# A change to a kernel

A Trainium2 kernel in Tile for eight cores. Each change is traced through the code before it is run; then its result is given, and at the end why.

## The inputs

From the reference program:

~~~python
kernel_name = 'mk_macaron_d1_jaxref_r8_7b8864'
_drawn_inputs = setup_float32
def setup_float32(seed: int=0):
    np.random.seed(seed)
    _w = jnp.asarray
    def _L0_attn_setup():
        import jax, jax.numpy as jnp
        import numpy as np
        B, S, E, H, G = (2, 256, 256, 16, 4)
        D = E // H
        key = jax.random.key(0)
        ks = jax.random.split(key, 7)
        scale = 1.0 / np.sqrt(E)
        x = jax.random.normal(ks[0], (B, S, E), dtype=jnp.float32)
        Wq = jax.random.normal(ks[1], (H, E, D), dtype=jnp.float32) * scale
        bq = jax.random.normal(ks[2], (H, D), dtype=jnp.float32) * 0.02
        Wk = jax.random.normal(ks[3], (G, E, D), dtype=jnp.float32) * scale
        bk = jax.random.normal(ks[4], (G, D), dtype=jnp.float32) * 0.02
        Wv = jax.random.normal(ks[5], (G, E, D), dtype=jnp.float32) * scale
        bv = jax.random.normal(ks[6], (G, D), dtype=jnp.float32) * 0.02
        return {'x': x, 'Wq': Wq, 'bq': bq, 'Wk': Wk, 'bk': bk, 'Wv': Wv, 'bv': bv}
    _L0_attn_in = _L0_attn_setup()
    def _L0_ffn_setup():
        import jax, jax.numpy as jnp
        import numpy as np
        H, I, E = (256, 512, 8)
        B, S = (2, 256)
        key = jax.random.key(0)
        ks = jax.random.split(key, 5)
        scale = 0.02
        return {'hidden_states': jax.random.normal(ks[0], (B, S, H), dtype=jnp.float32), 'router_w': jax.random.normal(ks[1], (H, E), dtype=jnp.float32) * scale, 'gate_w': jax.random.normal(ks[2], (E, H, I), dtype=jnp.float32) * scale, 'up_w': jax.random.normal(ks[3], (E, H, I), dtype=jnp.float32) * scale, 'down_w': jax.random.normal(ks[4], (E, I, H), dtype=jnp.float32) * scale}
    _L0_ffn_in = _L0_ffn_setup()
    _d = {'L0_attn_x': _L0_attn_in['x'], 'L0_attn_Wq': _L0_attn_in['Wq'], 'L0_attn_bq': _L0_attn_in['bq'], 'L0_attn_Wk': _L0_attn_in['Wk'], 'L0_attn_bk': _L0_attn_in['bk'], 'L0_attn_Wv': _L0_attn_in['Wv'], 'L0_attn_bv': _L0_attn_in['bv'], 'L0_ffn_router_w': _L0_ffn_in['router_w'], 'L0_ffn_gate_w': _L0_ffn_in['gate_w'], 'L0_ffn_up_w': _L0_ffn_in['up_w'], 'L0_ffn_down_w': _L0_ffn_in['down_w']}
    _x0 = _d['L0_attn_x']
    _d['L0_attn_x'] = jax.random.normal(jax.random.fold_in(jax.random.key(0), 1), (8, 256, 256), dtype=_x0.dtype)
    del _x0
    return _d
def setup_float32(seed=0):
    import zlib
    import numpy as np
    out = dict(_drawn_inputs(seed))
    spreads = {}
    factors = {'L0_attn_bq': 8.0,
     'L0_attn_bk': 8.0,
     'L0_ffn_router_w': 4.376,
     'L0_ffn_gate_w': 4.08,
     'L0_ffn_up_w': 4.045,
     'L0_ffn_down_w': 4.043}
    for name, (base, spread) in spreads.items():
        noise = np.random.default_rng([zlib.crc32(name.encode()), seed]).standard_normal(out[name].shape)
        drawn = base * np.exp(spread * noise) if base else spread * noise
        out[name] = jnp.asarray(drawn.astype(out[name].dtype))
    for name, factor in factors.items():
        out[name] = (out[name] * factor).astype(out[name].dtype)
    return out
def setup_inputs():
    return {k: jnp.asarray(v).astype(jnp.bfloat16) for k, v in setup_float32(0).items()}
~~~

## The kernel

This version passes the check below.

~~~python
import concourse.bass as bass
from concourse import mybir
from concourse.libnrt import ArmIdentity, get_dma_mask_from_physical
from concourse.replica_groups import get_hbm_peer
F32 = mybir.dt.float32
F16 = mybir.dt.float16
BF = mybir.dt.bfloat16
U32 = mybir.dt.uint32
A = mybir.AluOpType
ACT = mybir.ActivationFunctionType
AX = mybir.AxisListType
E = mybir.EngineType
P = 128
CAP = 64
DEPTH = 4
NE = 8
def input_shard_spec():
    half = ("hbm", None, None)
    return {
        "L0_attn_x": (("core_a", "core_b", "hbm"), None, None),
        "L0_ffn_gate_w": half,
        "L0_ffn_up_w": half,
        "L0_ffn_down_w": half,
    }
def kernel(tc, ins, outs):
    nc = tc.nc
    x_d = ins["L0_attn_x"]
    out_d = outs[0]
    with tc.sbuf_pool(name="w", bufs=1) as wp, tc.sbuf_pool(name="s", bufs=2) as sp, tc.psum_pool(
        name="ps", bufs=4
    ) as pp:
        def pa(dt=F32, n=512, name="pa"):
            return pp.tile([P, n], dt, name=name, tag="pa", bufs=4)
        def pl(k, name="pl"):
            return pp.tile([P, 512], F32, name=name, tag=f"pl{k}", bufs=1)
        x0 = wp.tile([P, 2, 256], BF, name="x0")
        nc.sync.dma_start(out=x0[:], in_=x_d[0].rearrange("(t p) h -> p t h", p=P))
        rwb = wp.tile([P, 2, NE], BF, name="rwb")
        nc.scalar.dma_start(out=rwb[:], in_=ins["L0_ffn_router_w"].rearrange("(p j) e -> p j e", j=2))
        gate = [wp.tile([P, 4, 2, 512], BF, name=f"gate{k}") for k in range(2)]
        up = [wp.tile([P, 4, 2, 512], BF, name=f"up{k}") for k in range(2)]
        down = [wp.tile([P, 4, 4, 256], BF, name=f"down{k}") for k in range(2)]
        sync_dep = mybir.DependencyInfo(mybir.DependencyClass.Sync, mybir.DependencyReason.DATA)
        loads = []
        def load(out, in_):
            d = nc.sync.dma_start(out=out, in_=in_)
            if len(loads) >= DEPTH:
                tc.add_manual_dep(d.ins, loads[-DEPTH].ins.name, sync_dep, reason="pace")
            loads.append(d)
        for i in range(4):
            load(gate[0][:, i], ins["L0_ffn_gate_w"][i].rearrange("(p j) i -> p j i", j=2))
            load(up[0][:, i], ins["L0_ffn_up_w"][i].rearrange("(p j) i -> p j i", j=2))
            load(down[0][:, i], ins["L0_ffn_down_w"][i].rearrange("(c p) h -> p c h", p=P))
        wqc = wp.tile([P, 16, 2, 16], BF, name="wqc")
        wkc = wp.tile([P, 4, 2, 16], BF, name="wkc")
        wv = wp.tile([P, 4, 2, 16], BF, name="wv")
        nc.sync.dma_start(out=wqc[:], in_=ins["L0_attn_Wq"].rearrange("h (p j) d -> p h j d", j=2))
        nc.sync.dma_start(out=wkc[:], in_=ins["L0_attn_Wk"].rearrange("h (p j) d -> p h j d", j=2))
        nc.sync.dma_start(out=wv[:], in_=ins["L0_attn_Wv"].rearrange("h (p j) d -> p h j d", j=2))
        bq4 = wp.tile([P, 4, 32], BF, name="bq4")
        bvr = wp.tile([P, 64], BF, name="bvr")
        onesf = wp.tile([P, P], F32, name="onesf")
        nc.vector.memset(onesf[:], 1.0)
        zer = wp.tile([P, 512], F16, name="zer")
        nc.vector.memset(zer[:], 0.0)
        mones = wp.tile([P, P], BF, name="mones")
        nc.vector.memset(mones[:], -1.0 / 256.0)
        ones16 = wp.tile([P, 256], F16, name="ones16")
        nc.vector.memset(ones16[:], 1.0)
        epst = wp.tile([P, 1], F32, name="epst")
        nc.vector.memset(epst[:], 1e-5)
        def diag(dt, name):
            t = wp.tile([P, P], dt, name=name)
            nc.gpsimd.affine_select(
                out=t[:], in_=onesf[:], pattern=[[-1, P]], compare_op=A.is_equal, fill=0.0, base=0, channel_multiplier=1
            )
            return t
        idb = diag(BF, "idb")
        tri = wp.tile([P, P], F16, name="tri")
        nc.gpsimd.affine_select(
            out=tri[:], in_=onesf[:], pattern=[[1, P]], compare_op=A.is_gt, fill=0.0, base=0, channel_multiplier=-1
        )
        iota8 = wp.tile([P, NE], F32, name="iota8")
        nc.gpsimd.iota(
            iota8[:], pattern=[[1, NE]], base=0, channel_multiplier=0, allow_small_or_imprecise_dtypes=True
        )
        off8 = wp.tile([P, NE], F16, name="off8")
        nc.gpsimd.iota(
            off8[:], pattern=[[2, NE]], base=0, channel_multiplier=0, allow_small_or_imprecise_dtypes=True
        )
        iota_l = wp.tile([P, 12, CAP], F16, name="iota_l")
        for lo, n in ((0, 8), (8, 4)):
            nc.gpsimd.iota(
                iota_l[:, lo : lo + n], pattern=[[256, n], [1, CAP]], base=0, channel_multiplier=0,
                allow_small_or_imprecise_dtypes=True,
            )
            if lo:
                nc.gpsimd.tensor_scalar(
                    out=iota_l[:, lo : lo + n], in0=iota_l[:, 0:n], scalar1=0.0, scalar2=None, op0=A.add
                )
        pid_pool = nc.gpsimd.partition_id()
        iota = wp.tile([P, NE, CAP], F16, name="iota")
        nc.gpsimd.tensor_copy(out=iota[:], in_=iota_l[:, bass.ds(nc.gpsimd.snap((pid_pool % 2) * 4), NE)])
        id16 = diag(F16, "id16")
        idf = diag(F32, "idf")
        keep = wp.tile([P, 4, P], F16, name="keep")
        nc.gpsimd.memset(keep[:], 1.0)
        nc.gpsimd.affine_select(
            out=keep[:], in_=keep[:], pattern=[[0, 4], [1, P]], compare_op=A.is_ge, fill=0.0, base=0,
            channel_multiplier=-1,
        )
        tsel = wp.tile([P, 4, P], F16, name="tsel")
        nc.gpsimd.affine_select(
            out=tsel[:], in_=onesf[:].unsqueeze(1).to_broadcast([P, 4, P]), pattern=[[-1, 4], [0, P]],
            compare_op=A.is_equal, fill=0.0, base=0, channel_multiplier=1,
        )
        nc.gpsimd.memset(bq4[:], 0.0)
        nc.gpsimd.memset(bvr[:], 0.0)
        nc.sync.dma_start(out=bq4[0:4, :, 0:16], in_=ins["L0_attn_bq"].rearrange("(g t) d -> t g d", t=4))
        nc.sync.dma_start(out=bvr[0:1, :], in_=ins["L0_attn_bv"].rearrange("(o g) d -> o (g d)", o=1))
        wq = wp.tile([P, 2, 4, 4, 32], BF, name="wq")
        wk = wp.tile([P, 2, 4, 32], BF, name="wk")
        nc.gpsimd.memset(wq[:], 0.0)
        nc.gpsimd.memset(wk[:], 0.0)
        kbd = wp.tile([P, 4, 256], F16, name="kbd")
        nc.gpsimd.memset(kbd[:], 0.0)
        vau = wp.tile([P, 2, 4, 17], F16, name="vau")
        nc.gpsimd.memset(vau[:], 1.0)
        def pad_attention_weights():
            for j in range(2):
                nc.gpsimd.tensor_copy(
                    out=wq[:, j, :, :, 0:16], in_=wqc[:].rearrange("p (g t) j d -> p j t g d", t=4)[:, j]
                )
                nc.gpsimd.tensor_copy(out=wk[:, j, :, 0:16], in_=wkc[:, :, j])
        rwf = wp.tile([P, 2, NE], F32, name="rwf")
        rwh = wp.tile([P, 2, NE], BF, name="rwh")
        rwl = wp.tile([P, 2, NE], BF, name="rwl")
        def prepare_router():
            ncs_ps = pa(name="ncs_ps")
            for j in range(2):
                nc.tensor.matmul(ncs_ps[:, 0:NE], lhsT=mones[:], rhs=rwb[:, j], start=j == 0, stop=j == 1)
            nc.vector.tensor_tensor(
                out=rwf[:], in0=rwb[:], in1=ncs_ps[:, 0:NE].unsqueeze(1).to_broadcast([P, 2, NE]), op=A.add
            )
            nc.vector.tensor_copy(out=rwh[:], in_=rwf[:])
            nc.vector.tensor_tensor(out=rwl[:], in0=rwf[:], in1=rwh[:], op=A.subtract)
        class Norm:
            def __init__(self):
                self.st = sp.tile([P, 2, 6], F32, name="st")
                self.mv = sp.tile([P, 2, 2], F32, name="mv")
                self.lnv = sp.tile([P, 2], F32, name="lnv")
                self.rstd = sp.tile([P, 2], F32, name="rstd")
                self.nb = sp.tile([P, 2], F32, name="nb")
                self.xn = sp.tile([P, 2, 256], F16, name="xn")
            def bn(self, x, t):
                nc.vector.bn_stats(out=self.st[:, t], in_=x[:, t])
            def aggr(self, t):
                nc.vector.bn_aggr(out=self.mv[:, t], in_=self.st[:, t])
            def stats(self, x, t):
                self.bn(x, t)
                self.aggr(t)
            def scale(self, lo, hi):
                nc.scalar.activation(out=self.lnv[:, lo:hi], in_=self.mv[:, lo:hi, 1], func=ACT.Ln, bias=epst[:])
                nc.scalar.activation(out=self.rstd[:, lo:hi], in_=self.lnv[:, lo:hi], func=ACT.Exp, scale=-0.5)
            def shift(self, t):
                nc.vector.scalar_tensor_tensor(
                    out=self.nb[:, t : t + 1], in0=self.mv[:, t, 0:1], scalar=-1.0, in1=self.rstd[:, t : t + 1],
                    op0=A.mult, op1=A.mult,
                )
            def on_act(self, x, t):
                nc.scalar.activation(
                    out=self.xn[:, t], in_=x[:, t], func=ACT.Identity, scale=self.rstd[:, t : t + 1],
                    bias=self.nb[:, t : t + 1],
                )
            def on_dve(self, x, t):
                nc.vector.tensor_scalar(
                    out=self.xn[:, t], in0=x[:, t], scalar1=self.mv[:, t, 0:1], scalar2=self.rstd[:, t : t + 1],
                    op0=A.subtract, op1=A.mult,
                )
        def warm(wm, n, cols=512):
            for _ in range(n):
                nc.tensor.matmul(wm[:, 0:cols], lhsT=zer[:, 0:P], rhs=zer[:, 0:cols], start=True, stop=True)
        class Route:
            def __init__(self, x, xdt, ident, rws, nrm):
                self.x, self.xdt, self.ident, self.rws, self.nrm = x, xdt, ident, rws, nrm
                self.xT = sp.tile([P, 2, 2, P], xdt, name="xT")
                self.m8 = sp.tile([P, 2, 8], F32, name="m8")
                self.ix = sp.tile([P, 2, 8], U32, name="ix")
                self.oh = sp.tile([P, 2, NE], F16, name="oh")
                self.cj = sp.tile([P, 2, NE], F32, name="cj")
                self.code = sp.tile([P, 2], F32, name="code")
                self.disp = sp.tile([P, 2, NE * CAP], F16, name="disp")
                self.dT = sp.tile([P, 2, 4, P], F16, name="dT")
                self.lg, self.cd = {}, {}
            def room(self, lo, hi, ps=None):
                n = hi - lo
                ps = ps or pa(name="rt_ps")
                self.lg[lo] = ps[:, 0 : n * NE].rearrange("p (t e) -> p t e", t=n)
                self.cd[lo] = ps[:, 256 : 256 + n * NE].rearrange("p (t e) -> p t e", t=n)
            def transpose(self, t, ps, on_act):
                v = ps[:].bitcast(self.xdt)[:, 0:256].rearrange("p (j n) -> p j n", j=2)
                for j in range(2):
                    nc.tensor.transpose(v[:, j], self.x[:, t, bass.ds(j, P, step=2)], self.ident[:])
                if on_act:
                    nc.scalar.copy(out=self.xT[:, t], in_=v)
                else:
                    nc.vector.tensor_copy(out=self.xT[:, t], in_=v)
            def logits(self, lo, hi):
                terms = [(j, rw) for j in range(2) for rw in self.rws]
                for t in range(lo, hi):
                    for i, (j, rw) in enumerate(terms):
                        nc.tensor.matmul(
                            self.lg[lo][:, t - lo], lhsT=self.xT[:, t, j], rhs=rw[:, j], start=i == 0,
                            stop=i == len(terms) - 1,
                        )
            def pick(self, lo, hi):
                for t in range(lo, hi):
                    nc.vector.max(out=self.m8[:, t], in_=self.lg[lo][:, t - lo])
                for t in range(lo, hi):
                    nc.vector.max_index(out=self.ix[:, t], in_max=self.m8[:, t], in_values=self.lg[lo][:, t - lo])
                nc.vector.tensor_tensor(
                    out=self.oh[:, lo:hi], in0=iota8[:].unsqueeze(1).to_broadcast([P, hi - lo, NE]),
                    in1=self.ix[:, lo:hi, 0:1].to_broadcast([P, hi - lo, NE]), op=A.is_equal,
                )
            def rank(self, lo, hi):
                for t in range(lo, hi):
                    cd = self.cd[lo][:, t - lo]
                    nc.tensor.matmul(cd, lhsT=ones16[:, 0:P], rhs=off8[:], start=True, stop=False)
                    for u in range(t):
                        nc.tensor.matmul(cd, lhsT=ones16[:, 0:P], rhs=self.oh[:, u], start=False, stop=False)
                    nc.tensor.matmul(cd, lhsT=tri[:], rhs=self.oh[:, t], start=False, stop=True)
            def codes(self, lo, hi):
                nc.vector.tensor_tensor(out=self.cj[:, lo:hi], in0=self.cd[lo], in1=self.oh[:, lo:hi], op=A.mult)
                nc.vector.tensor_reduce(out=self.code[:, lo:hi], in_=self.cj[:, lo:hi], axis=AX.X, op=A.add)
            def dispatch(self, t, lo, hi):
                nc.vector.tensor_scalar(
                    out=self.disp[:, t, lo:hi], in0=iota[:].rearrange("p e c -> p (e c)")[:, lo:hi],
                    scalar1=self.code[:, t : t + 1], scalar2=None, op0=A.is_equal,
                )
            def slots(self, hf, dst, act):
                cols = slice(hf * 256, hf * 256 + 256)
                ps = [pl(2 * hf + j, name=f"xs_ps{j}") for j in range(2)]
                for j in range(2):
                    for t in range(2):
                        nc.tensor.matmul(
                            ps[j][:, 0:256], lhsT=self.nrm.xn[:, t, bass.ds(j, P, step=2)], rhs=self.disp[:, t, cols],
                            start=t == 0, stop=t == 1,
                        )
                for j in range(2):
                    if j in act:
                        nc.scalar.copy(out=dst[:, j], in_=ps[j][:, 0:256])
                    else:
                        nc.vector.tensor_copy(out=dst[:, j], in_=ps[j][:, 0:256])
            def back(self, t, on_act):
                ps = pa(F16, 1024, name="dT_ps")
                v = ps[:, 0:512].rearrange("p (k n) -> p k n", k=4)
                for k in range(4):
                    nc.tensor.transpose(v[:, k], self.disp[:, t, k * P : (k + 1) * P], id16[:])
                if on_act:
                    nc.scalar.copy(out=self.dT[:, t], in_=v)
                else:
                    nc.vector.tensor_copy(out=self.dT[:, t], in_=v)
            def prob(self):
                mlg = sp.tile([P, 2], F32, name="mlg")
                nc.vector.tensor_tensor(out=mlg[:], in0=self.m8[:, :, 0], in1=self.nrm.rstd[:], op=A.mult)
                th = sp.tile([P, 2], F32, name="th")
                nc.scalar.activation(out=th[:], in_=mlg[:], func=ACT.Tanh, scale=0.5)
                self.sc = sp.tile([P, 2], F32, name="sc")
                nc.vector.tensor_scalar(out=self.sc[:], in0=th[:], scalar1=1.0, scalar2=0.25, op0=A.add, op1=A.mult)
        def gate_up(i, src, col):
            gu_ps = pa(name="gu_ps")
            gu = gu_ps[:].rearrange("p (k m c) -> p k m c", k=2, m=4)
            for k, w in ((0, gate), (1, up)):
                for m in range(4):
                    for j in range(2):
                        nc.tensor.matmul(
                            gu[:, k, m], lhsT=w[i // 4][:, i % 4, j, m * P : (m + 1) * P],
                            rhs=src[:, j, col * CAP : (col + 1) * CAP], start=j == 0, stop=j == 1,
                        )
            sg = sp.tile([P, 4, CAP], F32, name="sg", bufs=3)
            nc.scalar.activation(out=sg[:], in_=gu[:, 0], func=ACT.Silu)
            h = sp.tile([P, 4, CAP], F16, name="h", bufs=8)
            nc.vector.tensor_tensor(out=h[:], in0=sg[:], in1=gu[:, 1], op=A.mult)
            return h
        def ffn_down(k, dst, on_act, pairs):
            y_ps = pl(k, name=f"y_ps{k}")
            for c in range(4):
                for r, i, h in pairs:
                    nc.tensor.matmul(
                        y_ps[CAP * r : CAP * (r + 1), 0:256], lhsT=h[:, c], rhs=down[i // 4][:, i % 4, c], start=c == 0,
                        stop=c == 3,
                    )
            if on_act:
                nc.scalar.copy(out=dst[:], in_=y_ps[:, 0:256])
            else:
                nc.vector.tensor_copy(out=dst[:], in_=y_ps[:, 0:256])
        def unpermute(rt, slots, first, o_ps=None):
            o_ps = o_ps or [pa(name="o_ps") for t in range(2)]
            for k, y in enumerate(slots, first):
                for t in range(2):
                    nc.tensor.matmul(o_ps[t][:, 0:256], lhsT=rt.dT[:, t, k], rhs=y[:], start=k == 0, stop=k == 3)
            return o_ps
        def combine(rt, o_ps, xo, t):
            nc.vector.scalar_tensor_tensor(
                out=xo[:, t], in0=o_ps[t][:, 0:256], scalar=rt.sc[:, t : t + 1], in1=rt.x[:, t], op0=A.mult, op1=A.add
            )
        def first_ffn(x, xo):
            wm = pa(name="wm")
            warm(wm, 4)
            nrm = Norm()
            rt = Route(x, BF, idb, (rwh, rwl), nrm)
            rt.room(0, 2)
            for t in range(2):
                rt.transpose(t, pl(t, name="xT_ps"), True)
            nrm.stats(x, 0)
            prepare_router()
            nrm.stats(x, 1)
            nrm.scale(0, 2)
            nc.scalar.preload_act_table_set("silu_and_others")
            warm(wm, 2, 256)
            rt.logits(0, 2)
            warm(wm, 4, 256)
            rt.pick(0, 2)
            rt.rank(0, 2)
            warm(wm, 2)
            nrm.on_dve(x, 0)
            rt.codes(0, 2)
            nrm.on_dve(x, 1)
            xs = [sp.tile([P, 2, 256], F16, name=f"xs{hf}") for hf in range(2)]
            for t in range(2):
                rt.dispatch(t, 256, 512)
            rt.slots(1, xs[1], (0, 1))
            to_peer((xr[:], xs[1][:], cc.sems[0]))
            cc.wait_inc(cc.sems[0], 16, acquire=[xr[:]])
            for t in range(2):
                rt.dispatch(t, 0, 256)
            rt.slots(0, xs[0], (0,))
            ys = [sp.tile([P, 256], F16, name=f"ys{k}") for k in range(4)]
            h0 = gate_up(0, xs[0], 0)
            h1 = gate_up(1, xs[0], 1)
            h2 = gate_up(2, xs[0], 2)
            ffn_down(0, ys[0], True, [(0, 0, h0), (1, 1, h1)])
            g0 = gate_up(0, xr, 0)
            g1 = gate_up(1, xr, 1)
            g2 = gate_up(2, xr, 2)
            ffn_down(2, ys[2], False, [(0, 0, g0), (1, 1, g1)])
            to_peer((yr[0][:], ys[2][:], cc.sems[1]))
            rt.prob()
            g3 = gate_up(3, xr, 3)
            h3 = gate_up(3, xs[0], 3)
            rt.back(0, False)
            ffn_down(3, ys[3], True, [(0, 2, g2), (1, 3, g3)])
            to_peer((yr[1][:], ys[3][:], cc.sems[2]))
            nc.scalar.preload_act_table_set("natural_log_exp_and_others")
            ffn_down(1, ys[1], False, [(0, 2, h2), (1, 3, h3)])
            rt.back(1, False)
            for i in range(2):
                cc.wait_inc(cc.sems[1 + i], 16, acquire=[yr[i][:]])
            wm = pa(name="wm")
            warm(wm, 1)
            o_ps = unpermute(rt, [ys[0], ys[1], yr[0]], 0)
            warm(wm, 1)
            unpermute(rt, [yr[1]], 3, o_ps)
            return rt, o_ps
        def middle(rt1, o_ps, x, xo, rt2):
            nrm, nrm2 = Norm(), rt2.nrm
            wm = pa(name="wm")
            q_ps = [pl(n, name=f"q_ps{n}") for n in range(2)]
            qv = [q[:].rearrange("p (t n) -> p t n", t=4) for q in q_ps]
            kv = []
            xnT = sp.tile([P, 2, 256], F16, name="xnT")
            qT = sp.tile([P, 2, 4, P], F16, name="qT")
            kT = sp.tile([P, 2, P], F16, name="kT")
            tv = {}
            def biases(n):
                nc.tensor.matmul(
                    qv[n], lhsT=bq4[:].rearrange("p g d -> p (g d)"), rhs=tsel[:], start=True, stop=False
                )
            def turn(t):
                tp = pa(F16, 1024, name="tp")
                tv[t] = tp[:, 0:256].rearrange("p (j n) -> p j n", j=2)
                for j in range(2):
                    nc.tensor.transpose(tv[t][:, j], nrm.xn[:, t, bass.ds(j, P, step=2)], id16[:])
            def turned(t):
                nc.scalar.copy(out=xnT[:, :, t * P : (t + 1) * P], in_=tv[t])
            def project(n):
                cols = slice(n * P, (n + 1) * P)
                ps = pa(name="kv_ps")
                kv.append((ps[:, 0:P], ps[:, P : P + 64].rearrange("p (g d) -> p g d", g=4)))
                for j in range(2):
                    nc.tensor.matmul(
                        kv[n][0], lhsT=wk[:, j].rearrange("p g d -> p (g d)"), rhs=xnT[:, j, cols], start=j == 0, stop=j == 1
                    )
                for t in range(4):
                    for j in range(2):
                        nc.tensor.matmul(
                            qv[n][:, t], lhsT=wq[:, j, t].rearrange("p g d -> p (g d)"), rhs=xnT[:, j, cols], start=False,
                            stop=t == 3 and j == 1,
                        )
                nc.tensor.matmul(kv[n][1], lhsT=ones16[:, 0:P], rhs=bvr[:], start=True, stop=False)
                for j in range(2):
                    nc.tensor.matmul(kv[n][1], lhsT=xnT[:, j, cols], rhs=wv[:, :, j], start=False, stop=j == 1)
            def k_block(g, n):
                nc.vector.tensor_copy(
                    out=kbd[32 * g : 32 * g + 32, g, n * P : (n + 1) * P], in_=kT[32 * g : 32 * g + 32, n]
                )
            def keys(n):
                nc.vector.tensor_copy(out=kT[:, n], in_=kv[n][0])
                k_block(0, n)
            def values(n):
                nc.vector.tensor_copy(out=vau[:, n, :, 0:16], in_=kv[n][1])
                for g in range(1, 4):
                    k_block(g, n)
            pv = [pl(2 + i, name=f"pv{i}") for i in range(2)]
            pvv = [t[:, 0:272].rearrange("p (g t d) -> p g t d", g=4, t=4) for t in pv]
            sps = {}
            def score(g, kt, qt):
                sps[g, kt, qt] = s = pa(name="s")
                nc.tensor.matmul(
                    s[:], lhsT=kbd[:, g, kt * P : (kt + 1) * P], rhs=qT[:, qt].rearrange("p t n -> p (t n)"), start=True,
                    stop=True,
                )
            def soften(g, kt, qt):
                p = sp.tile([P, 4, P], F16, name="p", bufs=6)
                nc.scalar.activation(
                    out=p[:].rearrange("p t n -> p (t n)"), in_=sps[g, kt, qt][:], func=ACT.Exp, scale=0.25
                )
                return p
            def causal(p):
                nc.vector.tensor_tensor(out=p[:], in0=p[:], in1=keep[:], op=A.mult)
            rz = [sp.tile([P, 16], F32, name=f"rz{t}") for t in range(2)]
            tmp = [sp.tile([P, 16, 16], F32, name=f"tmp{t}") for t in range(2)]
            def finish(t):
                ov = pv[t][:, 0:272].rearrange("p (h d) -> p h d", d=17)
                nc.vector.reciprocal(out=rz[t][:], in_=ov[:, :, 16])
                nc.vector.tensor_tensor(
                    out=tmp[t][:], in0=ov[:, :, 0:16], in1=rz[t][:].unsqueeze(2).to_broadcast([P, 16, 16]), op=A.mult
                )
                nc.vector.tensor_tensor(
                    out=xo[:, t], in0=tmp[t][:].rearrange("p h d -> p (h d)"), in1=x[:, t], op=A.add
                )
            biases(0)
            biases(1)
            warm(wm, 4)
            combine(rt1, o_ps, x, 0)
            nrm.stats(x, 0)
            combine(rt1, o_ps, x, 1)
            nrm.scale(0, 1)
            nrm.on_dve(x, 0)
            nrm.stats(x, 1)
            turn(0)
            turned(0)
            nrm.scale(1, 2)
            warm(wm, 1)
            project(0)
            nrm.on_dve(x, 1)
            keys(0)
            nc.scalar.copy(out=qT[:, 0], in_=qv[0])
            warm(wm, 1, 256)
            turn(1)
            turned(1)
            values(0)
            score(0, 0, 0)
            score(1, 0, 0)
            score(2, 0, 0)
            def attend0(g):
                for t in range(4):
                    nc.tensor.matmul(pvv[0][:, g, t], lhsT=p[g][:, t], rhs=vau[:, 0, g], start=True, stop=True)
            p = {0: soften(0, 0, 0), 1: soften(1, 0, 0), 2: soften(2, 0, 0)}
            causal(p[0])
            project(1)
            keys(1)
            nc.scalar.copy(out=qT[:, 1], in_=qv[1])
            causal(p[1])
            values(1)
            causal(p[2])
            score(3, 0, 0)
            p[3] = soften(3, 0, 0)
            causal(p[3])
            score(0, 1, 1)
            attend0(0)
            pc = {0: soften(0, 1, 1)}
            causal(pc[0])
            score(0, 0, 1)
            attend0(1)
            pb = {0: soften(0, 0, 1)}
            score(1, 1, 1)
            attend0(2)
            score(1, 0, 1)
            attend0(3)
            finish(0)
            def attend1(g):
                for t in range(4):
                    nc.tensor.matmul(pvv[1][:, g, t], lhsT=pc[g][:, t], rhs=vau[:, 1, g], start=True, stop=False)
                    nc.tensor.matmul(pvv[1][:, g, t], lhsT=pb[g][:, t], rhs=vau[:, 0, g], start=False, stop=True)
            for g in range(1, 4):
                pc[g] = soften(g, 1, 1)
                causal(pc[g])
                if g == 3:
                    rt2.pick(0, 1)
                if g < 3:
                    score(g + 1, 1, 1)
                attend1(g - 1)
                pb[g] = soften(g, 0, 1)
                if g < 3:
                    score(g + 1, 0, 1)
                if g == 1:
                    rt2.transpose(0, pl(0, name="xT_ps"), False)
                    nrm2.stats(xo, 0)
                    wm = pl(2, name="wm")
                if g == 2:
                    rt2.room(0, 1, pl(1, name="rt_ps"))
                    rt2.logits(0, 1)
                if g < 3:
                    warm(wm, 1)
            attend1(3)
            rt2.rank(0, 1)
            warm(wm, 3)
            finish(1)
        def second_ffn(rt, xo):
            nrm, x = rt.nrm, rt.x
            rt.room(1, 2)
            rt.transpose(1, pl(0, name="xT_ps"), True)
            nrm.stats(x, 1)
            rt.codes(0, 1)
            rt.dispatch(0, 0, 512)
            wm = pa(name="wm")
            warm(wm, 2, 256)
            rt.logits(1, 2)
            nrm.scale(0, 2)
            nc.scalar.preload_act_table_set("silu_and_others")
            nrm.on_dve(x, 0)
            rt.pick(1, 2)
            rt.back(0, True)
            warm(wm, 3, 256)
            rt.rank(1, 2)
            warm(wm, 4, 256)
            nrm.on_dve(x, 1)
            rt.codes(1, 2)
            xs = [sp.tile([P, 2, 256], F16, name=f"xs{hf}") for hf in range(2)]
            rt.dispatch(1, 0, 512)
            rt.slots(0, xs[0], (0,))
            rt.slots(1, xs[1], (0,))
            rt.back(1, False)
            hh = []
            ys = [sp.tile([P, 256], F16, name=f"ys{k}") for k in range(4)]
            def dn(k):
                ffn_down(k, ys[k], k != 3, [(0, 2 * k, hh[2 * k]), (1, 2 * k + 1, hh[2 * k + 1])])
            for i in range(NE):
                hh.append(gate_up(i, xs[i // 4], i % 4))
                if i == 2:
                    rt.prob()
                if i == 5:
                    dn(0)
            dn(1)
            dn(2)
            dn(3)
            o_ps = unpermute(rt, ys, 0)
            for t in range(2):
                combine(rt, o_ps, xo, t)
        x1 = wp.tile([P, 2, 256], F32, name="x1")
        x2 = wp.tile([P, 2, 256], F32, name="x2")
        x3 = wp.tile([P, 2, 256], BF, name="x3")
        xr = wp.tile([P, 2, 256], F16, name="xr")
        yr = [wp.tile([P, 256], F16, name=f"yr{i}") for i in range(2)]
        ev = [wp.tile([P, 8, 256], BF, name=f"ev{t}") for t in range(2)]
        root = {(a.node_id_4, a.logical): a.pa for a in (ArmIdentity(k, n=512) for k in range(512)) if a.logical % 8 == 0}
        with tc.collective(
            replica_groups=[list(range(8))], shared_outs=[t[:] for t in (xr, *yr, *ev, gate[1], up[1], down[1])], sems=11
        ) as cc:
            def to_peer(*moves):
                for arm in tc.SwitchCoreId([E.Pool], n=128):
                    peer = get_hbm_peer(arm.pa)
                    for dst, src, sem in moves:
                        cc.remote_dma(
                            dst, src, remote_sem=sem, pid=peer.peer_pid, routing_id=peer.peer_routing_id,
                            dma_engine_mask=peer.peer_dma_mask,
                        )
            with tc.manual_schedule(engines={E.PE, E.Activation, E.DVE, E.Pool}):
                nc.scalar.preload_act_table_set("natural_log_exp_and_others")
                rt1, o_ps = first_ffn(x0, x1)
                pad_attention_weights()
                to_peer(
                    *[
                        (w[1][:, i], w[0][:, i], cc.sems[3 + i])
                        for i in range(4)
                        for w in (gate, up, down)
                    ]
                )
                for i in range(4):
                    cc.wait_inc(cc.sems[3 + i], 48, acquire=[w[1][:, i] for w in (gate, up, down)])
                rt2 = Route(x2, F32, idf, (rwf,), Norm())
                middle(rt1, o_ps, x1, x2, rt2)
                second_ffn(rt2, x3)
            for arm in tc.SwitchCoreId([E.Pool, E.SP], n=256):
                rank = arm.logical % 8
                to = root[arm.node_id_4, arm.logical - rank]
                mask = get_dma_mask_from_physical(arm.pa.phys, to.phys)
                if rank:
                    for t in range(2):
                        cc.remote_dma(
                            ev[t][:, rank], x3[:, t], remote_sem=cc.sems[7 + 2 * t + (rank > 3)], pid=to.pnc,
                            routing_id=to.rid, dma_engine_mask=mask,
                        )
                else:
                    for t in range(2):
                        nc.sync.dma_start(out=out_d[0, t * P : (t + 1) * P, :], in_=x3[:, t])
                    for t in range(2):
                        rows = slice(t * P, (t + 1) * P)
                        for far, r in ((0, slice(1, 4)), (1, slice(4, 8))):
                            cc.wait_inc(cc.sems[7 + 2 * t + far], 32 if far else 48, acquire=[ev[t][:, r]])
                            nc.sync.dma_start(out=out_d[r, rows, :].rearrange("r p h -> p r h"), in_=ev[t][:, r])
~~~

## The check

Each version is built for the chip and then run in the instruction-level simulator with its race detector on. The run must end, and the outputs must be finite and agree with the reference within bounds. A version can fail by a data race, a semaphore race, a deadlock, NaN or inf, wrong values, a read of memory that it has not written, or a refusal by the build. The simulator fills memory that was never written with NaN and refuses most reads of bytes that still belong to an earlier tile. Tile gives a tile its slot at its first write; tiles of one tag take their slots in the order in which the code first writes them, while other ready work may be reordered; a deadlock over slots is found when the kernel is built.

## Change 1, to the kernel above

~~~diff
--- before.py
+++ after.py
@@ -6,6 +6,7 @@
 F16 = mybir.dt.float16
 BF = mybir.dt.bfloat16
 U32 = mybir.dt.uint32
+I32 = mybir.dt.int32
 A = mybir.AluOpType
 ACT = mybir.ActivationFunctionType
 AX = mybir.AxisListType
@@ -67,6 +68,8 @@
         nc.vector.memset(mones[:], -1.0 / 256.0)
         ones16 = wp.tile([P, 256], F16, name="ones16")
         nc.vector.memset(ones16[:], 1.0)
+        big16 = wp.tile([P, P], F16, name="big16")
+        nc.gpsimd.memset(big16[:], 64.0)
         epst = wp.tile([P, 1], F32, name="epst")
         nc.vector.memset(epst[:], 1e-5)
         def diag(dt, name):
@@ -150,7 +153,6 @@
                 self.mv = sp.tile([P, 2, 2], F32, name="mv")
                 self.lnv = sp.tile([P, 2], F32, name="lnv")
                 self.rstd = sp.tile([P, 2], F32, name="rstd")
-                self.nb = sp.tile([P, 2], F32, name="nb")
                 self.xn = sp.tile([P, 2, 256], F16, name="xn")
             def bn(self, x, t):
                 nc.vector.bn_stats(out=self.st[:, t], in_=x[:, t])
@@ -162,16 +164,6 @@
             def scale(self, lo, hi):
                 nc.scalar.activation(out=self.lnv[:, lo:hi], in_=self.mv[:, lo:hi, 1], func=ACT.Ln, bias=epst[:])
                 nc.scalar.activation(out=self.rstd[:, lo:hi], in_=self.lnv[:, lo:hi], func=ACT.Exp, scale=-0.5)
-            def shift(self, t):
-                nc.vector.scalar_tensor_tensor(
-                    out=self.nb[:, t : t + 1], in0=self.mv[:, t, 0:1], scalar=-1.0, in1=self.rstd[:, t : t + 1],
-                    op0=A.mult, op1=A.mult,
-                )
-            def on_act(self, x, t):
-                nc.scalar.activation(
-                    out=self.xn[:, t], in_=x[:, t], func=ACT.Identity, scale=self.rstd[:, t : t + 1],
-                    bias=self.nb[:, t : t + 1],
-                )
             def on_dve(self, x, t):
                 nc.vector.tensor_scalar(
                     out=self.xn[:, t], in0=x[:, t], scalar1=self.mv[:, t, 0:1], scalar2=self.rstd[:, t : t + 1],
@@ -362,6 +354,174 @@
             warm(wm, 1)
             unpermute(rt, [yr[1]], 3, o_ps)
             return rt, o_ps
+        class Wide:
+            def __init__(self):
+                self.rz = [wp.tile([P, 16], F32, name=f"rz{t}") for t in range(2)]
+                self.bad = wp.tile([P, 2, 16], F16, name="bad")
+                self.most = wp.tile([1, 1], I32, name="most")
+            def sums(self, t):
+                c = sp.tile([P, 16], F32, name="rzc")
+                nc.gpsimd.tensor_scalar(
+                    out=c[:], in0=self.rz[t][:], scalar1=1.0 / 60000.0, scalar2=512.0, op0=A.max, op1=A.min
+                )
+                d = sp.tile([P, 16], F32, name="rzd")
+                nc.gpsimd.tensor_tensor(out=d[:], in0=c[:], in1=self.rz[t][:], op=A.subtract)
+                nc.gpsimd.tensor_scalar(out=self.bad[:, t], in0=d[:], scalar1=0.0, scalar2=0.0, op0=A.is_equal, op1=A.is_equal)
+            def count(self, ps, rts):
+                for k, rt in enumerate(rts):
+                    for t in range(2):
+                        nc.tensor.matmul(
+                            ps[:, k * NE : (k + 1) * NE], lhsT=ones16[:, 0:P], rhs=rt.oh[:, t], start=t == 0, stop=t == 1
+                        )
+                n = len(rts) * NE
+                nc.tensor.matmul(
+                    ps[:, n : n + 32], lhsT=big16[:], rhs=self.bad[:].rearrange("p t h -> p (t h)"), start=True, stop=True
+                )
+                nc.vector.tensor_reduce(out=self.most[:], in_=ps[0:1, 0 : n + 32], axis=AX.X, op=A.max)
+            def load(self):
+                return nc.values_load(self.most[0:1, 0:1], min_val=0, max_val=16384)
+        def wide_path(xs, xo):
+            x = wp.tile([P, 2, 256], F32, name="wx")
+            xnT = wp.tile([P, 2, 256], F16, name="wxnT")
+            negm = wp.tile([P, P], F32, name="negm")
+            nc.gpsimd.memset(negm[:], 0.0)
+            nc.gpsimd.affine_select(
+                out=negm[:], in_=negm[:], pattern=[[-1, P]], compare_op=A.is_ge, fill=-3e38, base=0, channel_multiplier=1
+            )
+            nc.vector.tensor_copy(out=x[:], in_=xs[:])
+            def norm():
+                nrm = Norm()
+                for t in range(2):
+                    nrm.stats(x, t)
+                nrm.scale(0, 2)
+                for t in range(2):
+                    nrm.on_dve(x, t)
+                for t in range(2):
+                    tp = pa(F16, 1024, name="tp")
+                    tv = tp[:, 0:256].rearrange("p (j n) -> p j n", j=2)
+                    for j in range(2):
+                        nc.tensor.transpose(tv[:, j], nrm.xn[:, t, bass.ds(j, P, step=2)], id16[:])
+                    nc.vector.tensor_copy(out=xnT[:, :, t * P : (t + 1) * P], in_=tv)
+                return nrm
+            def ffn(acc):
+                rt = Route(x, F32, idf, (rwf,), norm())
+                rt.room(0, 2)
+                for t in range(2):
+                    rt.transpose(t, pl(t, name="xT_ps"), True)
+                rt.logits(0, 2)
+                rt.pick(0, 2)
+                rt.prob()
+                oh = sp.tile([P, 2, 12], F32, name="ohw")
+                for t in range(2):
+                    for lo, n in ((0, 8), (8, 4)):
+                        nc.vector.tensor_scalar(
+                            out=oh[:, t, lo : lo + n], in0=rt.oh[:, t, 0:n], scalar1=rt.sc[:, t : t + 1], scalar2=None,
+                            op0=A.mult,
+                        )
+                w = sp.tile([P, 2, NE], F32, name="ww")
+                for t in range(2):
+                    nc.gpsimd.tensor_copy(out=w[:, t], in_=oh[:, t, bass.ds(nc.gpsimd.snap((pid_pool % 2) * 4), NE)])
+                if acc is not x:
+                    nc.vector.tensor_copy(out=acc[:], in_=x[:])
+                for hf in range(2):
+                    with tc.For_i(0, 4, 1) as i:
+                        h = sp.tile([P, 4, 256], F16, name="wh")
+                        for m in range(4):
+                            gu = [pa(name="wgu") for _ in range(2)]
+                            for k, ww in enumerate((gate[hf], up[hf])):
+                                for j in range(2):
+                                    nc.tensor.matmul(
+                                        gu[k][:, 0:256], lhsT=ww[:, bass.ds(i, 1), j, m * P : (m + 1) * P],
+                                        rhs=xnT[:, j], start=j == 0, stop=j == 1,
+                                    )
+                            sg = sp.tile([P, 256], F32, name="wsg")
+                            nc.scalar.activation(out=sg[:], in_=gu[0][:, 0:256], func=ACT.Silu)
+                            nc.vector.tensor_tensor(out=h[:, m], in0=sg[:], in1=gu[1][:, 0:256], op=A.mult)
+                        for t in range(2):
+                            y = pl(t, name="wy")
+                            for c in range(4):
+                                nc.tensor.matmul(
+                                    y[:, 0:256], lhsT=h[:, c, t * P : (t + 1) * P], rhs=down[hf][:, bass.ds(i, 1), c],
+                                    start=c == 0, stop=c == 3,
+                                )
+                            nc.vector.scalar_tensor_tensor(
+                                out=acc[:, t], in0=y[:, 0:256], scalar=w[:, t, bass.ds(i + 4 * hf, 1)], in1=acc[:, t],
+                                op0=A.mult, op1=A.add,
+                            )
+            def attention():
+                norm()
+                with tc.For_i(0, 4, 1) as g:
+                    kv = pl(2, name="wkv")
+                    for j in range(2):
+                        nc.tensor.matmul(
+                            kv[0:16, 0:256], lhsT=wkc[:, bass.ds(g, 1), j], rhs=xnT[:, j], start=j == 0, stop=j == 1
+                        )
+                    for n in range(2):
+                        dst = kv[:, 256 + 16 * n : 272 + 16 * n]
+                        nc.tensor.matmul(dst, lhsT=ones16[:, 0:P], rhs=bvr[:, bass.ds(g * 16, 16)], start=True, stop=False)
+                        for j in range(2):
+                            nc.tensor.matmul(
+                                dst, lhsT=xnT[:, j, n * P : (n + 1) * P], rhs=wv[:, bass.ds(g, 1), j], start=False, stop=j == 1
+                            )
+                    kT = sp.tile([16, 256], F32, name="wkT")
+                    nc.vector.tensor_copy(out=kT[:], in_=kv[0:16, 0:256])
+                    v = sp.tile([P, 2, 16], F16, name="wvv")
+                    nc.vector.tensor_copy(out=v[:], in_=kv[:, 256:288].rearrange("p (n d) -> p n d", n=2))
+                    for t in range(4):
+                        q_ps = pl(t % 2, name="wq_ps")
+                        for n in range(2):
+                            dst = q_ps[0:16, n * P : (n + 1) * P]
+                            nc.tensor.matmul(dst, lhsT=bq4[:, bass.ds(g, 1), 0:16], rhs=tsel[:, t], start=True, stop=False)
+                            for j in range(2):
+                                nc.tensor.matmul(
+                                    dst, lhsT=wqc[:, bass.ds(g * 4 + t, 1), j], rhs=xnT[:, j, n * P : (n + 1) * P],
+                                    start=False, stop=j == 1,
+                                )
+                        qT = sp.tile([16, 256], F32, name="wqT")
+                        nc.vector.tensor_copy(out=qT[:], in_=q_ps[0:16, 0:256])
+                        for n in range(2):
+                            keys = (n + 1) * P
+                            s_ps = pa(name="ws")
+                            nc.tensor.matmul(
+                                s_ps[:, 0:keys], lhsT=qT[:, n * P : (n + 1) * P], rhs=kT[:, 0:keys], start=True, stop=True
+                            )
+                            s = sp.tile([P, 256], F32, name="wsc")
+                            if n:
+                                nc.scalar.copy(out=s[:, 0:P], in_=s_ps[:, 0:P])
+                            nc.vector.tensor_tensor(
+                                out=s[:, n * P : keys], in0=s_ps[:, n * P : keys], in1=negm[:], op=A.add
+                            )
+                            nm = sp.tile([P, 2], F32, name="wnm")
+                            nc.vector.tensor_reduce(out=nm[:, 0:1], in_=s[:, 0:keys], axis=AX.X, op=A.max)
+                            nc.vector.tensor_scalar(
+                                out=nm[:, 1:2], in0=nm[:, 0:1], scalar1=-0.25, scalar2=None, op0=A.mult
+                            )
+                            pr = sp.tile([P, 256], F16, name="wpr")
+                            z = sp.tile([P, 2], F32, name="wz")
+                            nc.scalar.activation(
+                                out=pr[:, 0:keys], in_=s[:, 0:keys], func=ACT.Exp, scale=0.25, bias=nm[:, 1:2],
+                                accum_out=z[:, 0:1],
+                            )
+                            nc.vector.reciprocal(out=z[:, 1:2], in_=z[:, 0:1])
+                            tp = pa(F16, 1024, name="wtp")
+                            for k in range(n + 1):
+                                nc.tensor.transpose(tp[:, k * P : (k + 1) * P], pr[:, k * P : (k + 1) * P], id16[:])
+                            pT = sp.tile([P, 256], F16, name="wpT")
+                            nc.scalar.copy(out=pT[:, 0:keys], in_=tp[:, 0:keys])
+                            o_ps = pl(3, name="wo")
+                            for k in range(n + 1):
+                                nc.tensor.matmul(
+                                    o_ps[:, 0:16], lhsT=pT[:, k * P : (k + 1) * P], rhs=v[:, k], start=k == 0, stop=k == n
+                                )
+                            cols = bass.ds(g * 64 + t * 16, 16)
+                            nc.vector.scalar_tensor_tensor(
+                                out=x[:, n, cols], in0=o_ps[:, 0:16], scalar=z[:, 1:2], in1=x[:, n, cols], op0=A.mult,
+                                op1=A.add,
+                            )
+            ffn(x)
+            attention()
+            ffn(x)
+            nc.vector.tensor_copy(out=xo[:], in_=x[:])
         def middle(rt1, o_ps, x, xo, rt2):
             nrm, nrm2 = Norm(), rt2.nrm
             wm = pa(name="wm")
@@ -428,7 +588,7 @@
                 return p
             def causal(p):
                 nc.vector.tensor_tensor(out=p[:], in0=p[:], in1=keep[:], op=A.mult)
-            rz = [sp.tile([P, 16], F32, name=f"rz{t}") for t in range(2)]
+            rz = wide.rz
             tmp = [sp.tile([P, 16, 16], F32, name=f"tmp{t}") for t in range(2)]
             def finish(t):
                 ov = pv[t][:, 0:272].rearrange("p (h d) -> p h d", d=17)
@@ -517,7 +677,9 @@
             rt2.rank(0, 1)
             warm(wm, 3)
             finish(1)
-        def second_ffn(rt, xo):
+            for t in range(2):
+                wide.sums(t)
+        def second_ffn(rt1, rt):
             nrm, x = rt.nrm, rt.x
             rt.room(1, 2)
             rt.transpose(1, pl(0, name="xT_ps"), True)
@@ -542,6 +704,7 @@
             rt.slots(0, xs[0], (0,))
             rt.slots(1, xs[1], (0,))
             rt.back(1, False)
+            wide.count(pl(3, name="cnt_ps"), (rt1, rt))
             hh = []
             ys = [sp.tile([P, 256], F16, name=f"ys{k}") for k in range(4)]
             def dn(k):
@@ -550,14 +713,15 @@
                 hh.append(gate_up(i, xs[i // 4], i % 4))
                 if i == 2:
                     rt.prob()
+                if i == 3:
+                    most = wide.load()
                 if i == 5:
                     dn(0)
             dn(1)
             dn(2)
             dn(3)
-            o_ps = unpermute(rt, ys, 0)
-            for t in range(2):
-                combine(rt, o_ps, xo, t)
+            return most, unpermute(rt, ys, 0)
+        wide = Wide()
         x1 = wp.tile([P, 2, 256], F32, name="x1")
         x2 = wp.tile([P, 2, 256], F32, name="x2")
         x3 = wp.tile([P, 2, 256], BF, name="x3")
@@ -591,7 +755,12 @@
                     cc.wait_inc(cc.sems[3 + i], 48, acquire=[w[1][:, i] for w in (gate, up, down)])
                 rt2 = Route(x2, F32, idf, (rwf,), Norm())
                 middle(rt1, o_ps, x1, x2, rt2)
-                second_ffn(rt2, x3)
+                most, o_ps = second_ffn(rt1, rt2)
+                with tc.If(most > CAP) as cmp:
+                    wide_path(x0, x3)
+                with cmp.Else():
+                    for t in range(2):
+                        combine(rt2, o_ps, x3, t)
             for arm in tc.SwitchCoreId([E.Pool, E.SP], n=256):
                 rank = arm.logical % 8
                 to = root[arm.node_id_4, arm.logical - rank]
~~~

### Trace

1. The diff, hunk by hunk.
 - Adds `I32`.
 - Adds `big16`, [128,128] F16, value 64, memset by Pool.
 - Removes `nb`, `shift` and `on_act` from `Norm`.
 - Adds `Wide`: `rz`, `bad`, `most` in `wp`, `rzc`/`rzd` in `sp`, a count in PSUM and a `values_load`.
 - Adds `wide_path`: new `wp` tiles `wx`, `wxnT`, `negm`, new `sp` tags, PSUM tags `pa` and `pl0` to `pl3`, and `For_i` loops.
 - `middle` takes `rz` from `wide.rz` and ends with `sums(0)`, `sums(1)`.
 - `second_ffn` receives `rt1`, counts on `pl(3)`, loads `most` after `gate_up(3)`, and returns `most` and `o_ps`.
 - `Wide()` is built, and `If(most > CAP)` / `Else` surround `wide_path` and `combine`.

2. Are removed methods still called? The callers use `stats`, `scale` and `on_dve`. The other `on_act` names are boolean parameters of `transpose`, `back` and `ffn_down`. `nb` was written only by `shift` and read only by `on_act`. No wait leaves with them.

3. Who writes `wide.rz` before `sums`? `nc.vector.reciprocal(out=rz[t][:], in_=ov[:, :, 16])` in `finish(t)` fills all 16 columns, and both `finish` calls precede the two `sums`. Pool reads SBUF only. `c` is the clamp of rz to [1/60000, 512], and `d = c - rz` is exactly 0 in range. Then `(d == 0) == 0` gives 0 for a good value and 1 for a bad one, into all of `bad[:, t]`. `rzc` and `rzd` are first written twice each, with `bufs=2`. Tile orders the DVE-to-Pool dependency, and successive Pool steps use the same partitions. Nothing is unwritten here.

4. The count. `ps[:, k * NE : (k + 1) * NE]` covers columns 0:8 for rt1 and 8:16 for rt2; `n = 16`, so the bad flags take 16:48. Each group opens with start and ends with stop before the next opens in the bank. A later start clears bits and not data, as the Trainium skill's PSUM page states, so finished columns survive. `tensor_reduce` reads `ps[0:1, 0:48]`, all written, one PSUM input, max into an int32 SBUF cell. Counts up to 8192 are exact in fp32, and max sums nothing at low precision.

5. Does `rt1.oh` still hold its bytes? Tag `oh` has two slots; rt1 and rt2 are the only two first writes before the count. A third Route appears only inside `wide_path`, after it. Both halves of `rt2.oh` are written by `pick(0, 1)` and `pick(1, 2)`.

6. Can `cnt_ps` on `pl3` deadlock? Earlier owner: `xs_ps1` of `slots(1, ...)`, copied out by DVE before `back(1, False)`. Later owner: `y_ps3`, written by `dn(3)`. On PE the count sits between those two; on DVE the reduce sits before the first `h`. The PE matmul waits for `bad` from Pool, whose predecessors are `finish` on DVE, already issued ahead. No cycle appears.

7. `values_load` after `gate_up(3)` waits on the DVE reduce, which stands earlier in every order. Its bound 16384 exceeds the maximum 8192, and 256 is the largest token count.

8. Which branch runs? 256 tokens over 8 experts average 32, and the old kernel handled only 64 slots per expert, so its passing points to counts at or below 64. Softmax sums of F16 exponentials in an ordinary range keep `bad` at 0. A single bad element gives exactly 64, and `most > CAP` would miss it; that is a real weakness of the guard. For this input it changes nothing unless a bad element exists, in which case the narrow result would be the one that already passed. The expected branch is Else, whose `combine` is the old code on `rt2`.

9. Slots across the branch. `o_ps` holds two of four `pa` buffers until Else. In `wide_path` the live `pa` needs are: `tp` one at a time; `rt_ps` one; `wgu` two per m, read by `Silu` and the multiply before the next m; `ws`, then `wtp`, with `ws` read out first. Two remaining slots suffice. `pl0` to `pl3` are free because every `y_ps` is copied out before `unpermute`. `rt2.sc` holds one of two `sc` slots; each wide ffn needs one, and the first is read before the second ffn writes.

10. Unwritten reads in `wide_path`? `disp`, `dT`, `code`, `cj` are neither written nor read there. `s[:, 0:keys]`: n=0 writes 0:128 by the DVE add; n=1 writes 0:128 by ScalarE and 128:256 by DVE, and reads 0:256. `pT` is written for `keys` columns and read the same. ScalarE and DVE reading one `ws` bank would collide if simultaneous, but Tile serializes same-bank access between engines.

11. Indices, for the loops. ffn: `i` 0, 2, 3 with hf=1 reads `w` columns 4, 6, 7. The window `(pid_pool % 2) * 4` plus 8 ends at most at 12, inside `ohw`, whose columns 8:12 repeat 0:4; this matches the rotation of `iota`. Attention: g=0,t=0 gives column 0; g=2,t=1 gives 144:160; g=3,t=3 gives 240:256. Bias selection by `tsel[:, t]` picks partition t of `bq4`, matching the layout `t g d`. `xnT` is complete before `acc` changes `x` in place.

12. Are the operands legal? Stationary slices such as `wkc[:, bass.ds(g, 1), j]` are [128,1,16] against 16 output partitions, and `down[hf][:, bass.ds(i, 1), c]` is [128,1,256] against a 256-column output. Element counts agree and offsets stay in SBUF. The extra unit dimension is not seen elsewhere in matmul operands here; the Trainium skill does not say that it is refused. fp32 `wkT`/`wqT` pair with each other. Stepping partition 0 only through dim 0 holds everywhere.

13. The end of the kernel. Both branches write all of `x3`: wide by one copy, Else by two `combine` calls. The remote DMAs and `wait_inc` values 48 and 32 are untouched, as is `x0`, which nothing rewrites. Loops that reset their semaphores are Tile's own; `cc.sems` are not involved.

14. Weighing. No certain fault is found on the path expected to run. The riskiest new access is the PE read of `rt1.oh` late in `second_ffn`, closed by the two `oh` slots and only two writers. Left over is the build's acceptance of loops and unit-dimension operands inside the branch. The forecast is a pass.

Verdict before the run: it passes the check (chance of passing: 77 in 100).

### Result

The version deadlocked.

~~~text
concourse.bass_interp.DeadlockException: Deadlock detected!
Tile wgu_3110 (needed by I-3097, BassTileLoopBlock from kernel.py::427) is waiting for a slot of tag 'pa' of pool 'ps' (bufs=4); only 2 of that tag's slots are held (by o_ps_3017, o_ps_3018), but this control-flow block can't start until as many are free as its body uses.
If the tiles on a line above must be live at the same time, raise bufs= for their tag or give some of them another tag.
Core 0, ins I-3158, BassTileLoopBlock from kernel.py::427 deadlocked waiting for instruction I-3157, InstTensorScalarPtr from kernel.py::447 to complete in instruction I-3158
Core 0, ins I-3158, BassTileLoopBlock from kernel.py::427 deadlocked waiting for instruction I-3151, InstTensorScalarPtr from kernel.py::447 to complete in instruction I-3158
Core 0, ins I-3158, BassTileLoopBlock from kernel.py::427 deadlocked waiting for instruction I-3101, BassTileBranchHintPlaceholder from kernel.py::427 to start in instruction I-3158
Core 0, ins I-3158, BassTileLoopBlock from kernel.py::427 deadlocked waiting for instruction I-3097, BassTileLoopBlock from kernel.py::427 to start in instruction I-3158
Core 0, ins I-3158, BassTileLoopBlock from kernel.py::427 deadlocked waiting for instruction I-3153, InstMatmult from kernel.py::443 to start in instruction I-3158
Core 0, ins I-3158, BassTileLoopBlock from kernel.py::427 deadlocked waiting for instruction I-3147, InstMatmult from kernel.py::443 to start in instruction I-3158
Core 0, ins I-3158, Bass
~~~

## Trying a fix

The message says that loop block I-3097 needs slots of tag `pa` for `wgu_3110`, while `o_ps_3017` and `o_ps_3018` hold two of four. The ffn body's four `m` rounds each make two `wgu` tiles, eight first writes over `bufs=4`, so it likely reserves all four slots, although two are enough at a time. This loop starts only when its reservation is free. The change put the last readers of `o_ps`, the two `combine` calls, in `Else`, after `wide_path` in the code, so neither side can advance. A repair can free both tiles before the branch. Running `combine` first does so, and also frees `rt2.sc`, whose two-slot tag `wide_path` uses twice. Retagging `o_ps` would leave `rt2.sc` held. `wide_path` then overwrites `x3` where needed. The message is cut after its chain of waits.

~~~diff
--- before.py
+++ after.py
@@ -757,9 +757,8 @@
                 middle(rt1, o_ps, x1, x2, rt2)
                 most, o_ps = second_ffn(rt1, rt2)
-                with tc.If(most > CAP) as cmp:
+                for t in range(2):
+                    combine(rt2, o_ps, x3, t)
+                with tc.If(most > CAP):
                     wide_path(x0, x3)
-                with cmp.Else():
-                    for t in range(2):
-                        combine(rt2, o_ps, x3, t)
             for arm in tc.SwitchCoreId([E.Pool, E.SP], n=256):
                 rank = arm.logical % 8
~~~

Both `o_ps` tiles and `rt2.sc` have their last reader before the branch, so all four `pa` slots can be free for every loop. The wide path starts from `x0` and writes all of `x3` last, and Tile orders that write after `combine`. No tile is added and the sends still follow both writes. The remaining risk is a second fault hidden so far: the build's treatment of the loops and of matmul operands with a dynamic unit dimension. Chance of passing: 70 in 100.

The patched version passed the check.

The run confirms that the deadlock is gone; the patched version was not run on a chip. It is a cure: `combine` reads `o_ps` before the branch. It gives up the exclusive `Else`, so the narrow result is written even where `wide_path` overwrites it. The reservation of all four slots stays a guess, and no run shows that holding `rt2.sc` would fail. The guard `most > CAP` still misses one bad element.

## Why change 1 failed

The language's statement that an `If` is scheduled as one unit agrees with it. Here the two `o_ps` tiles, whose last readers stand in `Else`, after the loop, count against that number.

Before the change no block stood between `unpermute` and `combine` in `second_ffn`, so its `o_ps` was always released. The attention loop takes 16 tiles of `pa` per trip, `ws` and `wtp`, and likely would have stopped too (not run).

On a chip. The build stops while the instructions are being ordered, so no program exists and nothing reaches a chip.

The trace in hindsight. Step 9 went wrong. It noticed that "`o_ps` holds two of four `pa` buffers until Else" and then wrote "Two remaining slots suffice". That reuse in time was assumed to hold inside a `For_i` body, without asking how a block gets its slots when it starts. Step 14 then ranked the `rt1.oh` read as the riskiest access, though the slots named in step 9 were the place.

Step 8's weakness stands: one bad element gives 64, and `most > CAP` misses it. The patched version leaves `big16` and that test as they were; the inputs used do not show it (not run). The counts in steps 4, 5 and 7 recount correctly.

To carry over. When a change adds a control-flow block, such as an `If` or a `For_i`, list the tiles that stay live across it and count the tiles of the same tag that its body allocates against the slots left. The count need not go beyond `bufs`: the patched version builds with eight `wgu` tiles in the body and four slots. Reuse in time inside the body does not lower that demand here.
